# A change to a kernel

A Trainium2 kernel in Tile for eight cores. Each change is traced through the code before it is run; then its result is given, and at the end why.

## The inputs

From the reference program:

~~~python
kernel_name = 'mk_macaron_d1_jaxref_r4_9c28f5'
~~~

The reference program's inputs, by name, type and shape, before any split over the cores:

~~~text
L0_attn_x: bfloat16 [2, 2048, 256]
L0_attn_Wq: bfloat16 [256, 256]
L0_attn_Wk: bfloat16 [256, 256]
L0_attn_Wv: bfloat16 [256, 256]
L0_attn_bv: bfloat16 [256]
L0_attn_Wo: bfloat16 [256, 256]
L0_attn_bo: bfloat16 [256]
L0_ffn_W_fc: bfloat16 [1024, 256]
L0_ffn_W_proj: bfloat16 [256, 1024]
~~~

## The kernel

This version passes the check below.

~~~python
import ml_dtypes
import numpy as np
import concourse.bass as bass
from concourse import mybir
BF = mybir.dt.bfloat16
F32 = mybir.dt.float32
OP = mybir.AluOpType
ACT = mybir.ActivationFunctionType
AX = mybir.AxisListType
GB = 3
E = 256
NF = 1024
EPS = 1e-5
EXP_SCALE = 0.25
def input_shard_spec():
    return {}
def _spike_thresholds():
    beta, thr, steps = 0.9, 1.0, 5
    def count(y):
        m, n = 0.0, 0
        for _ in range(steps):
            reset = 1.0 if m > thr else 0.0
            m = beta * m + y - reset * thr
            n += 1 if m > thr else 0
        return n
    out = []
    for k in range(steps):
        lo, hi = 0.0, 4.0
        for _ in range(200):
            mid = 0.5 * (lo + hi)
            if count(mid) > k:
                hi = mid
            else:
                lo = mid
        out.append(float(lo))
    return out
def _rope_tables():
    d = np.arange(128) % 16
    inv = 1.0 / 10000.0 ** ((d // 2 * 2).astype(np.float64) / 16.0)
    tab = np.zeros((8, 128, 2, 2, 128), np.float32)
    sgn = np.where(d % 2 == 0, -1.0, 1.0)
    for r in range(8):
        for hf in range(2):
            pos = 1024 * hf + 128 * r + np.arange(128)
            ang = (pos[None, :].astype(np.float32) * inv[:, None].astype(np.float32)).astype(np.float64)
            tab[r, :, hf, 0, :] = np.cos(ang)
            tab[r, :, hf, 1, :] = np.sin(ang) * sgn[:, None]
    return tab.reshape(8 * 128, 512)
def kernel(tc, ins, outs):
    nc = tc.nc
    THR = _spike_thresholds()
    x_d, wq_d, wk_d, wv_d = ins["L0_attn_x"], ins["L0_attn_Wq"], ins["L0_attn_Wk"], ins["L0_attn_Wv"]
    bv_d, wo_d, bo_d = ins["L0_attn_bv"], ins["L0_attn_Wo"], ins["L0_attn_bo"]
    wfc_d, wpj_d = ins["L0_ffn_W_fc"], ins["L0_ffn_W_proj"]
    out_d = outs[0]
    rope_d = nc.inline_tensor(_rope_tables(), name="rope_tab")
    ident_d = nc.inline_tensor(np.eye(128).astype(ml_dtypes.bfloat16), name="ident_tab")
    pid = nc.sync.partition_id()
    import contextlib
    es = contextlib.ExitStack()
    with es:
        cst = es.enter_context(tc.tile_pool(name="cst", bufs=1))
        wk = es.enter_context(tc.tile_pool(name="wk", bufs=3))
        pp = es.enter_context(tc.tile_pool(name="pp", bufs=5))
        ps_s = es.enter_context(tc.tile_pool(name="ps_s", bufs=2, space=bass.MemoryType.PSUM))
        ps_a = es.enter_context(tc.tile_pool(name="ps_a", bufs=1, space=bass.MemoryType.PSUM))
        ps_m = es.enter_context(tc.tile_pool(name="ps_m", bufs=7 - 2 * GB, space=bass.MemoryType.PSUM))
        xs = {}
        for b in range(2):
            for hf in range(2):
                xs[b, hf] = cst.tile([128, E], BF, name=f"x_{b}_{hf}")
        def load_x(b, hf):
            nc.sync.dma_start(out=xs[b, hf][:], in_=x_d[b, bass.ds(pid * 128 + 1024 * hf, 128), :])
        ident = cst.tile([128, 128], BF, name="ident")
        wfc = cst.tile([128, 8, E], BF, name="wfc")
        wpj = cst.tile([128, 2, NF], BF, name="wpj")
        wqkv = cst.tile([128, 3, 2, E], BF, name="wqkv")
        rope = cst.tile([128, 2, 2, 128], F32, name="rope")
        wo = cst.tile([128, 2, E], BF, name="wo")
        bvr = cst.tile([1, E], BF, name="bvr")
        bo_t = cst.tile([128, E], BF, name="bo_t")
        nc.scalar.dma_start(out=ident[:], in_=ident_d[:, :])
        nc.scalar.dma_start(out=wfc[:, 0:4, :], in_=wfc_d[0:512, :].rearrange("(t p) e -> p t e", p=128))
        nc.scalar.dma_start(out=wfc[:, 4:8, :], in_=wfc_d[512:1024, :].rearrange("(t p) e -> p t e", p=128))
        nc.scalar.dma_start(out=wpj[:], in_=wpj_d[:, :].rearrange("(t p) e -> p t e", p=128))
        load_x(0, 0)
        load_x(0, 1)
        for i, w in enumerate((wq_d, wk_d, wv_d)):
            nc.sync.dma_start(out=wqkv[:, i, :, :], in_=w[:, :].rearrange("(t p) e -> p t e", p=128))
        nc.sync.dma_start(
            out=rope[:].rearrange("p a b c -> p (a b c)"), in_=rope_d[bass.ds(pid * 128, 128), :]
        )
        nc.sync.dma_start(out=bvr[:], in_=bv_d[:].rearrange("(o e) -> o e", o=1))
        nc.sync.dma_start(out=wo[:], in_=wo_d[:, :].rearrange("(t p) e -> p t e", p=128))
        nc.sync.dma_start(out=bo_t[:], in_=bo_d[:].rearrange("(o e) -> o e", o=1).to_broadcast([128, E]))
        load_x(1, 0)
        load_x(1, 1)
        mhalf = cst.tile([128, 1], F32, name="mhalf")
        nc.gpsimd.memset(mhalf[:], -0.5)
        LAST = (1, 1)
        qkr, vr, orv, gat = {}, {}, {}, {}
        for b in range(2):
            for hf in range(2):
                qkr[b, hf] = cst.tile([128, 8, 256], BF, name=f"qkr_{b}_{hf}")
                vr[b, hf] = cst.tile([16, 8, 2, 128], BF, name=f"vr_{b}_{hf}")
                if (b, hf) == LAST:
                    for n in range(2):
                        gat[b, hf, n] = cst.tile([64, 8, E], BF, name=f"gat_{b}_{hf}_{n}")
                else:
                    gat[b, hf, 0] = cst.tile([128, 8, E], BF, name=f"gat_{b}_{hf}")
                for c in range(2):
                    orv[b, hf, c] = cst.tile([128, 8, 32], F32, name=f"orv_{b}_{hf}_{c}")
        vaug = {}
        for b in range(2):
            for hf in range(2):
                vaug[b, hf] = cst.tile([128, 8, 2, 32], BF, name=f"vaug_{b}_{hf}")
                nc.gpsimd.memset(vaug[b, hf][:], 1.0)
        shared = [t[:] for g in (qkr, vr, orv, gat) for t in g.values()]
        cc = es.enter_context(
            tc.collective(replica_groups=[list(range(8))], shared_outs=shared, sems=20)
        )
        sem_i = [0]
        def next_sem():
            s = cc.sems[sem_i[0]]
            sem_i[0] += 1
            return s
        front_mode = [True]
        def scratch(dt, cols):
            n = 2048 // (4 if dt == F32 else 2)
            if cols <= n and not front_mode[0]:
                return ps_m.tile([128, n], dt, tag="m", name="pm")
            return ps_s.tile([128, GB * n], dt, tag="s", name="psb")
        es.enter_context(tc.manual_schedule())
        wfcT = cst.tile([128, 2, NF], BF, name="wfcT")
        wpjT = cst.tile([128, 8, E], BF, name="wpjT")
        wT = cst.tile([128, 3, 2, 2, 128], BF, name="wT")
        wTr = cst.tile([128, 2, 2, 2, 128], BF, name="wTr")
        woT = cst.tile([128, 2, E], BF, name="woT")
        woc = cst.tile([128, 2, 2, 128], BF, name="woc")
        bv_t = cst.tile([128, 2], F32, name="bv_t")
        bvp = cst.tile([1, 2, 128], BF, name="bvp")
        one = cst.tile([1, 1], BF, name="one")
        def w_fc(hh):
            ps = scratch(BF, 2048)
            for eh in range(2):
                for f in range(4):
                    o = (eh * 4 + f) * 128
                    nc.tensor.transpose(ps[:, o : o + 128], wfc[:, 4 * hh + f, 128 * eh : 128 * eh + 128], ident[:])
            nc.scalar.copy(wfcT[:, 0, 512 * hh : 512 * hh + 512], ps[:, 0:512])
            nc.vector.tensor_copy(wfcT[:, 1, 512 * hh : 512 * hh + 512], ps[:, 512:1024])
        def w_pj(hh):
            ps = scratch(BF, 2048)
            for f in range(4):
                for dh in range(2):
                    o = (f * 2 + dh) * 128
                    ft = 4 * hh + f
                    nc.tensor.transpose(ps[:, o : o + 128], wpj[:, dh, 128 * ft : 128 * ft + 128], ident[:])
            src = ps[:, 0:1024].rearrange("p (t e) -> p t e", t=4)
            (nc.vector.tensor_copy if hh else nc.scalar.copy)(wpjT[:, 4 * hh : 4 * hh + 4, :], src)
        def w_qkv(i):
            ps = scratch(BF, 512)
            for eh in range(2):
                for hh in range(2):
                    o = (eh * 2 + hh) * 128
                    nc.tensor.transpose(ps[:, o : o + 128], wqkv[:, i, hh, 128 * eh : 128 * eh + 128], ident[:])
            for eh in range(2):
                src = ps[:, eh * 256 : eh * 256 + 256].rearrange("p (S u d) -> p u S d", S=8, u=2)
                dst = wT[:, i, eh, :, :].rearrange("p u (S d) -> p u S d", S=8)
                (nc.vector.tensor_copy if eh else nc.scalar.copy)(dst, src)
            if i < 2:
                s = wT[:, i, :, :, :].rearrange("p a u (h two) -> p (a u h) two", two=2)
                t = wTr[:, i, :, :, :].rearrange("p a u (h two) -> p (a u h) two", two=2)
                nc.gpsimd.tensor_copy(t[:, :, 0], s[:, :, 1])
                nc.gpsimd.tensor_copy(t[:, :, 1], s[:, :, 0])
        def w_bv():
            nc.vector.memset(one[:], 1.0)
            nc.vector.tensor_copy(
                bvp[:].rearrange("p u (S d) -> p u S d", S=8), bvr[:].rearrange("p (S u d) -> p u S d", S=8, u=2)
            )
            ps = scratch(F32, 2)
            for u in range(2):
                nc.tensor.matmul(ps[:, u : u + 1], bvp[:, u, :], one[:], start=True, stop=True)
            nc.vector.tensor_copy(bv_t[:], ps[:, 0:2])
        def w_o():
            wov = wo[:].rearrange("p t (S u d) -> p t u S d", S=8, u=2)
            for t in range(2):
                nc.gpsimd.tensor_copy(woc[:, t, :, :].rearrange("p u (S d) -> p u S d", S=8), wov[:, t])
            ps = scratch(BF, 512)
            for u in range(2):
                for t in range(2):
                    o = (u * 2 + t) * 128
                    nc.tensor.transpose(ps[:, o : o + 128], woc[:, t, u, :], ident[:])
            nc.vector.tensor_copy(woT[:].rearrange("p u e -> p (u e)"), ps[:, 0:512])
        def layer_norm(src, p0, n, out):
            rows = slice(p0, p0 + n)
            st = wk.tile([128, 6], F32, tag="st", name="st")
            mv = wk.tile([128, 2], F32, tag="mv", name="mv")
            rs = wk.tile([128, 2], F32, tag="rs", name="rs")
            xn = wk.tile([128, E], BF, tag="xn", name="xn")
            xnT = wk.tile([128, 2, 128], BF, tag="xnT", name="xnT")
            nc.vector.bn_stats(st[rows], src[rows])
            nc.vector.bn_aggr(mv[rows], st[rows])
            nc.vector.tensor_scalar_add(rs[rows, 0:1], mv[rows, 1:2], EPS)
            nc.gpsimd.tensor_tensor(rs[rows, 1:2], rs[rows, 0:1], mhalf[rows], op=OP.pow)
            yield 1
            nc.vector.tensor_scalar(
                xn[rows], src[rows], scalar1=mv[rows, 0:1], scalar2=rs[rows, 1:2], op0=OP.subtract, op1=OP.mult
            )
            pt = scratch(BF, 256)
            for eh in range(2):
                nc.tensor.transpose(
                    pt[:, 128 * eh : 128 * eh + n], xn[rows, 128 * eh : 128 * eh + 128], ident[rows, rows]
                )
            nc.vector.tensor_copy(
                xnT[:, :, 0:n], pt[:, 0:256].rearrange("p (a b) -> p a b", a=2)[:, :, 0:n]
            )
            out.append(xnT)
            yield 1
        def ffn(xnT, p0, n, resid, dst, idle):
            rows = slice(p0, p0 + n)
            h = wk.tile([128, 8, 128], BF, tag="h", name="h")
            r = wk.tile([128, 8, 128], BF, tag="r", name="r")
            for half in range(2):
                pf = scratch(F32, 512)
                for f4 in range(4):
                    ft = half * 4 + f4
                    for eh in range(2):
                        nc.tensor.matmul(
                            pf[:, f4 * n : f4 * n + n],
                            wfcT[:, eh, 128 * ft : 128 * ft + 128],
                            xnT[:, eh, 0:n],
                            start=eh == 0,
                            stop=eh == 1,
                        )
                rr = r[:, half * 4 : half * 4 + 4, 0:n]
                hh = h[:, half * 4 : half * 4 + 4, 0:n]
                pv = pf[:, 0 : 4 * n].rearrange("p (a b) -> p a b", a=4)
                if idle:
                    nc.scalar.activation(rr, pv, ACT.Relu)
                    nc.vector.tensor_mul(hh, rr, rr)
                else:
                    nc.vector.tensor_scalar_max(rr, pv, 0.0)
                    nc.gpsimd.tensor_mul(hh, rr, rr)
                yield 1
            py = scratch(F32, 512)
            for ft in range(8):
                nc.tensor.matmul(
                    py[rows, 0:E], h[:, ft, 0:n], wpjT[:, ft, :], start=ft == 0, stop=ft == 7
                )
                if ft == 3 and not idle:
                    yield 1
            cnt = wk.tile([128, E], F32, tag="cnt", name="cnt")
            nc.vector.tensor_scalar(cnt[rows], py[rows, 0:E], scalar1=THR[0], scalar2=None, op0=OP.is_gt)
            for t in THR[1:]:
                nc.vector.scalar_tensor_tensor(
                    cnt[rows], py[rows, 0:E], t, cnt[rows], op0=OP.is_gt, op1=OP.add
                )
            nc.vector.scalar_tensor_tensor(dst[rows], cnt[rows], 0.1, resid[rows], op0=OP.mult, op1=OP.add)
            yield 2
        x1s = {}
        def stage1(b, hf, front):
            x = xs[b, hf]
            x1 = cst.tile([128, E], F32, name=f"x1_{b}_{hf}")
            o = []
            yield from layer_norm(x, 0, 128, o)
            yield from ffn(o[0], 0, 128, x, x1, front)
            yield from layer_norm(x1, 0, 128, o)
            xnT = o[1]
            t1 = wk.tile([128, 4, 128], BF, tag="t1", name="t1")
            t2 = wk.tile([128, 4, 128], BF, tag="t2", name="t2")
            qks = wk.tile([128, 2, 2, 128], BF, tag="qks", name="qks")
            for k, (w, tt) in enumerate(((wT, t1), (wTr, t2))):
                pt = scratch(F32, 512)
                for i in range(2):
                    for u in range(2):
                        c = (i * 2 + u) * 128
                        for eh in range(2):
                            nc.tensor.matmul(
                                pt[:, c : c + 128], w[:, i, eh, u, :], xnT[:, eh, :], start=eh == 0, stop=eh == 1
                            )
                tab = rope[:, hf, k, :].unsqueeze(1).to_broadcast([128, 4, 128])
                nc.vector.tensor_mul(tt[:], pt[:, 0:512].rearrange("p (a b) -> p a b", a=4), tab)
                if k == 0:
                    yield 1
            nc.vector.tensor_add(
                qks[:].rearrange("p u i t -> p i u t"),
                t1[:].rearrange("p (i u) t -> p i u t", i=2),
                t2[:].rearrange("p (i u) t -> p i u t", i=2),
            )
            sem = next_sem()
            inc = 0
            for rep in range(2):
                for u in range(2):
                    g = 32 * (2 * rep + u)
                    inc += cc.remote_dma_broadcast_einops(
                        qkr[b, hf][g : g + 16, :, :],
                        qks[:, u, :, :].rearrange("p i t -> p (i t)"),
                        remote_sem=sem,
                        rearrange="R (S d) f -> S d R f",
                    )
            yield 1
            pv = scratch(F32, 256)
            vs = wk.tile([128, 2, 128], BF, tag="vs", name="vs")
            for u in range(2):
                for eh in range(2):
                    nc.tensor.matmul(
                        pv[:, u * 128 : u * 128 + 128], wT[:, 2, eh, u, :], xnT[:, eh, :], start=eh == 0, stop=eh == 1
                    )
            for u in range(2):
                nc.vector.tensor_scalar_add(vs[:, u, :], pv[:, u * 128 : u * 128 + 128], bv_t[:, u : u + 1])
            inc += cc.remote_dma_broadcast_einops(
                vr[b, hf][:], vs[:], remote_sem=sem, rearrange="R (S d) u f -> S d R u f"
            )
            cc.wait_inc(sem, inc, acquire=[qkr[b, hf][:], vr[b, hf][:]])
            nc.gpsimd.tensor_tensor(x1[:], x1[:], bo_t[:], op=OP.add)
            x1s[b, hf] = x1
            yield 3
            pvt = scratch(BF, 256)
            for j in range(8):
                for u in range(2):
                    c = (j * 2 + u) * 16
                    nc.tensor.transpose(pvt[:, c : c + 16], vr[b, hf][0:16, j, u, :], ident[0:16, 0:16])
            nc.vector.tensor_copy(
                vaug[b, hf][:, :, :, 0:16], pvt[:, 0:256].rearrange("p (j u d) -> p j u d", j=8, u=2)
            )
        def stage2(b, hf, ns, idle):
            p0, m = 64 * ns[0], 64 * len(ns)
            onT = wk.tile([128, 2, 128], BF, tag="onT", name="onT")
            for k, n in enumerate(ns):
                ov = orv[b, hf, n][:].rearrange("p (a x) i -> p a x i", x=2)
                rd = wk.tile([128, 4, 32], F32, tag="rd", name="rd")
                nc.vector.reciprocal(rd[:], ov[:, :, 1, :])
                nc.vector.tensor_mul(
                    onT[:, :, 64 * k : 64 * k + 64].rearrange("p u (n i) -> p u n i", n=2),
                    ov[:, :, 0, :].rearrange("p (u n) i -> p u n i", u=2),
                    rd[:].rearrange("p (u n) i -> p u n i", u=2),
                )
                yield 1
            rows = slice(p0, p0 + m)
            po = scratch(F32, 256)
            for u in range(2):
                nc.tensor.matmul(po[rows, 0:E], onT[:, u, 0:m], woT[:, u, :], start=u == 0, stop=u == 1)
            x2 = wk.tile([128, E], F32, tag="x2", name="x2")
            nc.vector.tensor_add(x2[rows], po[rows, 0:E], x1s[b, hf][rows])
            o = []
            yield from layer_norm(x2, p0, m, o)
            ot = wk.tile([128, E], BF, tag="ot", name="ot")
            yield from ffn(o[0], p0, m, x2, ot, idle)
            sem = next_sem()
            key = (b, hf, ns[0])
            inc = cc.remote_dma_broadcast_einops(gat[key][:], ot[rows], remote_sem=sem, repeat="R p f -> S p R f")
            cc.wait_inc(sem, inc, acquire=[gat[key][:]])
            nc.sync.dma_start(
                out=out_d[b, 1024 * hf : 1024 * hf + 1024, :].rearrange("(R p) e -> p R e", p=128)[rows],
                in_=gat[key][:],
            )
        def unit_groups(hf):
            k0 = 8 * hf
            bank = {}
            for u in range(2):
                bank["A", u] = [(k0, u, 0, 0)]
                bank["B", u] = [(k0 + 1, u, 1, 0), (k0 + 7, u, 7, 448)]
                bank["C", u] = [(k0 + 2, u, 2, 0), (k0 + 6, u, 6, 384)]
                bank["D", u] = [(k0 + 3, u, 3, 0), (k0 + 5, u, 5, 320)]
                bank["E", u] = [(k0 + 4, u, 4, 0)]
            dg = [[("A", 0), ("A", 1), ("B", 0)], [("B", 1), ("C", 0), ("C", 1)], [("D", 0), ("D", 1)], [("E", 0), ("E", 1)]]
            groups = [([bank[k] for k in g], True) for g in dg]
            full = [[(kb, u, 0, 0)] for kb in range(8 * hf) for u in range(2)]
            groups += [(full[i : i + GB], False) for i in range(0, len(full), GB)]
            return groups
        KR = 16
        accs = ps_a.tile([128, 2, 256], F32, tag="acc", name="accs")
        class Unit:
            def __init__(self, k, b, hf, n):
                self.b, self.hf, self.n = b, hf, n
                self.acc = accs[:, k % 2, :]
                self.groups = unit_groups(hf)
                self.first = {0: True, 1: True}
                self.left = [sum(it[1] == u for g, _ in self.groups for bk in g for it in bk) for u in range(2)]
        def scores(un, g):
            sc = ps_s.tile([128, GB * 512], F32, tag="s", name="sc")
            qt = qkr[un.b, un.hf]
            used = set()
            for bi, bank in enumerate(g):
                u = bank[0][1]
                rt = u if u not in used else u + 2
                used.add(rt)
                for kb, _, S0, off in bank:
                    o = bi * 512 + off
                    nc.tensor.matmul(
                        sc[:, o : o + 64 * (8 - S0)],
                        qkr[un.b, kb // 8][32 * rt : 32 * rt + KR, kb % 8, 128:256],
                        qt[32 * rt : 32 * rt + KR, S0:8, 64 * un.n : 64 * un.n + 64],
                        start=True,
                        stop=True,
                    )
            return sc
        def expo(un, g, diag, sc):
            P = pp.tile([128, GB, 512], BF, tag="P", name="P")
            nb = len(g)
            w = 256 if g[0][0][2] == 4 else 512
            nc.scalar.activation(
                P[:, 0:nb, 0:w],
                sc[:].rearrange("p (a c) -> p a c", a=GB)[:, 0:nb, 0:w],
                ACT.Exp,
                scale=EXP_SCALE,
            )
            if diag:
                def mask(v, c):
                    nc.gpsimd.affine_select(
                        out=v, in_=v, pattern=[[0, c], [1, 64]], compare_op=OP.is_ge,
                        fill=0.0, base=64 * un.n, channel_multiplier=-1,
                    )
                mask(P[:, 0:nb, 0:64], nb)
                offs = [(bi, bk[1][3]) for bi, bk in enumerate(g) if len(bk) > 1]
                while offs:
                    bi, o = offs.pop(0)
                    c = 1
                    while offs and offs[0] == (bi + c, o):
                        offs.pop(0)
                        c += 1
                    mask(P[:, bi : bi + c, o : o + 64], c)
            return P
        def pv(un, g, P):
            for bi, bank in enumerate(g):
                for kb, u, S0, off in bank:
                    nS = 8 - S0
                    Pv = P[:, bi, off : off + 64 * nS].rearrange("p (S nh i) -> p nh S i", nh=2, i=32)
                    un.left[u] -= 1
                    for nh in range(2):
                        q = (u * 2 + nh) * 32
                        nc.tensor.matmul(
                            un.acc[q : q + 32, 32 * S0 : 256],
                            vaug[un.b, kb // 8][:, kb % 8, u, :],
                            Pv[:, nh],
                            start=un.first[u],
                            stop=un.left[u] == 0,
                            tile_position=(0, q),
                        )
                    un.first[u] = False
        def send_acc(un):
            os_ = wk.tile([128, 256], F32, tag="os", name="os")
            nc.vector.tensor_copy(os_[:], un.acc)
            sem = next_sem()
            key = (un.b, un.hf, un.n)
            inc = cc.remote_dma_broadcast_einops(
                orv[key][:],
                os_[:].rearrange("p (S i) -> p S i", S=8),
                remote_sem=sem,
                rearrange="R (a d) S i -> S (R d) a i",
                sizes={"a": 8, "d": 16},
            )
            cc.wait_inc(sem, inc, acquire=[orv[key][:]])
        ja = stage1(0, 0, True)
        jb = stage1(0, 1, True)
        next(ja)
        w_fc(0)
        w_fc(1)
        next(ja)
        next(jb)
        w_pj(0)
        w_pj(1)
        next(ja)
        next(jb)
        next(ja)
        w_qkv(0)
        w_qkv(1)
        next(ja)
        next(jb)
        w_qkv(2)
        w_bv()
        w_o()
        for _ in range(5):
            next(ja)
            next(jb)
        for _ in ja:
            pass
        for _ in jb:
            pass
        front_mode[0] = False
        order = [(0, 0, 0), (0, 0, 1), (0, 1, 0), (0, 1, 1), (1, 0, 0), (1, 0, 1), (1, 1, 0), (1, 1, 1)]
        units = [Unit(k, *o) for k, o in enumerate(order)]
        steps = [(un, gi) for un in units for gi in range(len(un.groups))]
        LAG = 2
        N = len(steps)
        starts = [
            (0, stage1(1, 0, False)),
            (8, stage1(1, 1, False)),
            (14, stage2(0, 0, [0, 1], False)),
            (31, stage2(0, 1, [0, 1], False)),
            (39, stage2(1, 0, [0, 1], False)),
            (47, stage2(1, 1, [0], False)),
        ]
        jobs = []
        scs, Ps = {}, {}
        def do_scores(i):
            un, gi = steps[i]
            scs[i] = scores(un, un.groups[gi][0])
        def do_pv(i):
            un, gi = steps[i]
            pv(un, un.groups[gi][0], Ps.pop(i))
            if gi == len(un.groups) - 1:
                send_acc(un)
        do_scores(0)
        for i in range(N):
            un, gi = steps[i]
            g, diag = un.groups[gi]
            if i + 1 < N:
                do_scores(i + 1)
            Ps[i] = expo(un, g, diag, scs.pop(i))
            if i >= LAG:
                do_pv(i - LAG)
            while starts and starts[0][0] <= i:
                jobs.append([i, starts.pop(0)[1]])
            for job in list(jobs):
                if job[0] <= i:
                    try:
                        job[0] = i + next(job[1])
                    except StopIteration:
                        jobs.remove(job)
        for i in range(N - LAG, N):
            do_pv(i)
        for job in jobs:
            for _ in job[1]:
                pass
        for _ in stage2(1, 1, [1], True):
            pass
~~~

## The check

Each version is built for the chip and then run in the instruction-level simulator with its race detector on. The run must end, and the outputs must be finite and agree with the reference within bounds. A version can fail by a data race, a semaphore race, a deadlock, NaN or inf, wrong values, a read of memory that it has not written, or a refusal by the build. The simulator fills memory that was never written with NaN and refuses most reads of bytes that still belong to an earlier tile. Tile gives a tile its slot at its first write; tiles of one tag take their slots in the order in which the code first writes them, while other ready work may be reordered; a deadlock over slots is found when the kernel is built.

## Change 1, to the kernel above

~~~diff
--- before.py
+++ after.py
@@ -35,16 +35,15 @@
         out.append(float(lo))
     return out
 def _rope_tables():
-    d = np.arange(128) % 16
-    inv = 1.0 / 10000.0 ** ((d // 2 * 2).astype(np.float64) / 16.0)
+    h = np.arange(128) % 8
+    inv = 1.0 / 10000.0 ** ((2 * h).astype(np.float64) / 16.0)
     tab = np.zeros((8, 128, 2, 2, 128), np.float32)
-    sgn = np.where(d % 2 == 0, -1.0, 1.0)
     for r in range(8):
         for hf in range(2):
             pos = 1024 * hf + 128 * r + np.arange(128)
             ang = (pos[None, :].astype(np.float32) * inv[:, None].astype(np.float32)).astype(np.float64)
             tab[r, :, hf, 0, :] = np.cos(ang)
-            tab[r, :, hf, 1, :] = np.sin(ang) * sgn[:, None]
+            tab[r, :, hf, 1, :] = np.sin(ang)
     return tab.reshape(8 * 128, 512)
 def kernel(tc, ins, outs):
     nc = tc.nc
@@ -79,6 +78,8 @@
         wo = cst.tile([128, 2, E], BF, name="wo")
         bvr = cst.tile([1, E], BF, name="bvr")
         bo_t = cst.tile([128, E], BF, name="bo_t")
+        bo10 = cst.tile([128, E], F32, name="bo10")
+        x10 = {k: cst.tile([128, E], F32, name=f"x10_{k[0]}_{k[1]}") for k in xs}
         nc.scalar.dma_start(out=ident[:], in_=ident_d[:, :])
         nc.scalar.dma_start(out=wfc[:, 0:4, :], in_=wfc_d[0:512, :].rearrange("(t p) e -> p t e", p=128))
         nc.scalar.dma_start(out=wfc[:, 4:8, :], in_=wfc_d[512:1024, :].rearrange("(t p) e -> p t e", p=128))
@@ -115,6 +116,8 @@
             for hf in range(2):
                 vaug[b, hf] = cst.tile([128, 8, 2, 32], BF, name=f"vaug_{b}_{hf}")
                 nc.gpsimd.memset(vaug[b, hf][:], 1.0)
+        for k in qkr:
+            nc.vector.memset(qkr[k][:], 0.0)
         shared = [t[:] for g in (qkr, vr, orv, gat) for t in g.values()]
         cc = es.enter_context(
             tc.collective(replica_groups=[list(range(8))], shared_outs=shared, sems=20)
@@ -124,24 +127,27 @@
             s = cc.sems[sem_i[0]]
             sem_i[0] += 1
             return s
-        front_mode = [True]
+        front_mode = [0]
         def scratch(dt, cols):
             n = 2048 // (4 if dt == F32 else 2)
-            if cols <= n and not front_mode[0]:
-                return ps_m.tile([128, n], dt, tag="m", name="pm")
-            return ps_s.tile([128, GB * n], dt, tag="s", name="psb")
+            if front_mode[0] is not None:
+                front_mode[0] += 1
+                if front_mode[0] % 3:
+                    return ps_s.tile([128, GB * n], dt, tag="s", name="psb")
+            return ps_m.tile([128, n], dt, tag="m", name="pm")
+        accs = ps_a.tile([128, 2, 256], F32, tag="acc", name="accs")
         es.enter_context(tc.manual_schedule())
         wfcT = cst.tile([128, 2, NF], BF, name="wfcT")
         wpjT = cst.tile([128, 8, E], BF, name="wpjT")
-        wT = cst.tile([128, 3, 2, 2, 128], BF, name="wT")
-        wTr = cst.tile([128, 2, 2, 2, 128], BF, name="wTr")
+        wqk = cst.tile([128, 2, 2, 2, 128], BF, name="wqk")
+        wv = cst.tile([128, 2, 2, 128], BF, name="wv")
         woT = cst.tile([128, 2, E], BF, name="woT")
         woc = cst.tile([128, 2, 2, 128], BF, name="woc")
         bv_t = cst.tile([128, 2], F32, name="bv_t")
         bvp = cst.tile([1, 2, 128], BF, name="bvp")
         one = cst.tile([1, 1], BF, name="one")
         def w_fc(hh):
-            ps = scratch(BF, 2048)
+            ps = scratch(BF, 1024)
             for eh in range(2):
                 for f in range(4):
                     o = (eh * 4 + f) * 128
@@ -149,7 +155,7 @@
             nc.scalar.copy(wfcT[:, 0, 512 * hh : 512 * hh + 512], ps[:, 0:512])
             nc.vector.tensor_copy(wfcT[:, 1, 512 * hh : 512 * hh + 512], ps[:, 512:1024])
         def w_pj(hh):
-            ps = scratch(BF, 2048)
+            ps = scratch(BF, 1024)
             for f in range(4):
                 for dh in range(2):
                     o = (f * 2 + dh) * 128
@@ -164,14 +170,16 @@
                     o = (eh * 2 + hh) * 128
                     nc.tensor.transpose(ps[:, o : o + 128], wqkv[:, i, hh, 128 * eh : 128 * eh + 128], ident[:])
             for eh in range(2):
-                src = ps[:, eh * 256 : eh * 256 + 256].rearrange("p (S u d) -> p u S d", S=8, u=2)
-                dst = wT[:, i, eh, :, :].rearrange("p u (S d) -> p u S d", S=8)
-                (nc.vector.tensor_copy if eh else nc.scalar.copy)(dst, src)
-            if i < 2:
-                s = wT[:, i, :, :, :].rearrange("p a u (h two) -> p (a u h) two", two=2)
-                t = wTr[:, i, :, :, :].rearrange("p a u (h two) -> p (a u h) two", two=2)
-                nc.gpsimd.tensor_copy(t[:, :, 0], s[:, :, 1])
-                nc.gpsimd.tensor_copy(t[:, :, 1], s[:, :, 0])
+                src = ps[:, eh * 256 : eh * 256 + 256]
+                if i < 2:
+                    src = src.rearrange("p (S u h two) -> p two u S h", S=8, u=2, two=2)
+                    for par in range(2):
+                        nc.scalar.copy(wqk[:, i, eh, par, :].rearrange("p (u S h) -> p u S h", u=2, S=8), src[:, par])
+                else:
+                    nc.scalar.copy(
+                        wv[:, eh, :, :].rearrange("p u (S d) -> p u S d", S=8),
+                        src.rearrange("p (S u d) -> p u S d", S=8, u=2),
+                    )
         def w_bv():
             nc.vector.memset(one[:], 1.0)
             nc.vector.tensor_copy(
@@ -191,7 +199,7 @@
                     o = (u * 2 + t) * 128
                     nc.tensor.transpose(ps[:, o : o + 128], woc[:, t, u, :], ident[:])
             nc.vector.tensor_copy(woT[:].rearrange("p u e -> p (u e)"), ps[:, 0:512])
-        def layer_norm(src, p0, n, out):
+        def layer_norm(src, p0, n, out, eps):
             rows = slice(p0, p0 + n)
             st = wk.tile([128, 6], F32, tag="st", name="st")
             mv = wk.tile([128, 2], F32, tag="mv", name="mv")
@@ -200,7 +208,7 @@
             xnT = wk.tile([128, 2, 128], BF, tag="xnT", name="xnT")
             nc.vector.bn_stats(st[rows], src[rows])
             nc.vector.bn_aggr(mv[rows], st[rows])
-            nc.vector.tensor_scalar_add(rs[rows, 0:1], mv[rows, 1:2], EPS)
+            nc.vector.tensor_scalar_add(rs[rows, 0:1], mv[rows, 1:2], eps)
             nc.gpsimd.tensor_tensor(rs[rows, 1:2], rs[rows, 0:1], mhalf[rows], op=OP.pow)
             yield 1
             nc.vector.tensor_scalar(
@@ -249,62 +257,59 @@
                 )
                 if ft == 3 and not idle:
                     yield 1
-            cnt = wk.tile([128, E], F32, tag="cnt", name="cnt")
-            nc.vector.tensor_scalar(cnt[rows], py[rows, 0:E], scalar1=THR[0], scalar2=None, op0=OP.is_gt)
-            for t in THR[1:]:
+            cur = resid
+            for t in THR:
                 nc.vector.scalar_tensor_tensor(
-                    cnt[rows], py[rows, 0:E], t, cnt[rows], op0=OP.is_gt, op1=OP.add
+                    dst[rows], py[rows, 0:E], t, cur[rows], op0=OP.is_gt, op1=OP.add
                 )
-            nc.vector.scalar_tensor_tensor(dst[rows], cnt[rows], 0.1, resid[rows], op0=OP.mult, op1=OP.add)
+                cur = dst
             yield 2
         x1s = {}
         def stage1(b, hf, front):
             x = xs[b, hf]
             x1 = cst.tile([128, E], F32, name=f"x1_{b}_{hf}")
             o = []
-            yield from layer_norm(x, 0, 128, o)
-            yield from ffn(o[0], 0, 128, x, x1, front)
-            yield from layer_norm(x1, 0, 128, o)
+            yield from layer_norm(x, 0, 128, o, EPS)
+            yield from ffn(o[0], 0, 128, x10[b, hf], x1, front)
+            yield from layer_norm(x1, 0, 128, o, 100.0 * EPS)
             xnT = o[1]
-            t1 = wk.tile([128, 4, 128], BF, tag="t1", name="t1")
-            t2 = wk.tile([128, 4, 128], BF, tag="t2", name="t2")
+            t1 = wk.tile([128, 2, 2, 128], BF, tag="t1", name="t1")
+            t2 = wk.tile([128, 2, 2, 128], BF, tag="t2", name="t2")
             qks = wk.tile([128, 2, 2, 128], BF, tag="qks", name="qks")
-            for k, (w, tt) in enumerate(((wT, t1), (wTr, t2))):
-                pt = scratch(F32, 512)
+            pt = scratch(F32, 512)
+            for par in range(2):
                 for i in range(2):
-                    for u in range(2):
-                        c = (i * 2 + u) * 128
-                        for eh in range(2):
-                            nc.tensor.matmul(
-                                pt[:, c : c + 128], w[:, i, eh, u, :], xnT[:, eh, :], start=eh == 0, stop=eh == 1
-                            )
+                    c = (par * 2 + i) * 128
+                    for eh in range(2):
+                        nc.tensor.matmul(
+                            pt[:, c : c + 128], wqk[:, i, eh, par, :], xnT[:, eh, :], start=eh == 0, stop=eh == 1
+                        )
+            for k, tt in enumerate((t1, t2)):
                 tab = rope[:, hf, k, :].unsqueeze(1).to_broadcast([128, 4, 128])
-                nc.vector.tensor_mul(tt[:], pt[:, 0:512].rearrange("p (a b) -> p a b", a=4), tab)
-                if k == 0:
-                    yield 1
-            nc.vector.tensor_add(
-                qks[:].rearrange("p u i t -> p i u t"),
-                t1[:].rearrange("p (i u) t -> p i u t", i=2),
-                t2[:].rearrange("p (i u) t -> p i u t", i=2),
-            )
+                nc.vector.tensor_mul(
+                    tt[:].rearrange("p a i t -> p (a i) t"), pt[:, 0:512].rearrange("p (a t) -> p a t", a=4), tab
+                )
+            nc.vector.tensor_sub(qks[:, 0], t1[:, 0], t2[:, 1])
+            nc.vector.tensor_add(qks[:, 1], t1[:, 1], t2[:, 0])
             sem = next_sem()
             inc = 0
             for rep in range(2):
                 for u in range(2):
-                    g = 32 * (2 * rep + u)
-                    inc += cc.remote_dma_broadcast_einops(
-                        qkr[b, hf][g : g + 16, :, :],
-                        qks[:, u, :, :].rearrange("p i t -> p (i t)"),
-                        remote_sem=sem,
-                        rearrange="R (S d) f -> S d R f",
-                    )
+                    for par in range(2):
+                        g = 32 * (2 * rep + u) + 8 * par
+                        inc += cc.remote_dma_broadcast_einops(
+                            qkr[b, hf][g : g + 8, :, :],
+                            qks[64 * u : 64 * u + 64, par, :, :].rearrange("p i t -> p (i t)"),
+                            remote_sem=sem,
+                            rearrange="R (S h) f -> S h R f",
+                        )
             yield 1
             pv = scratch(F32, 256)
             vs = wk.tile([128, 2, 128], BF, tag="vs", name="vs")
             for u in range(2):
                 for eh in range(2):
                     nc.tensor.matmul(
-                        pv[:, u * 128 : u * 128 + 128], wT[:, 2, eh, u, :], xnT[:, eh, :], start=eh == 0, stop=eh == 1
+                        pv[:, u * 128 : u * 128 + 128], wv[:, eh, u, :], xnT[:, eh, :], start=eh == 0, stop=eh == 1
                     )
             for u in range(2):
                 nc.vector.tensor_scalar_add(vs[:, u, :], pv[:, u * 128 : u * 128 + 128], bv_t[:, u : u + 1])
@@ -312,7 +317,7 @@
                 vr[b, hf][:], vs[:], remote_sem=sem, rearrange="R (S d) u f -> S d R u f"
             )
             cc.wait_inc(sem, inc, acquire=[qkr[b, hf][:], vr[b, hf][:]])
-            nc.gpsimd.tensor_tensor(x1[:], x1[:], bo_t[:], op=OP.add)
+            nc.gpsimd.tensor_tensor(x1[:], x1[:], bo10[:], op=OP.add)
             x1s[b, hf] = x1
             yield 3
             pvt = scratch(BF, 256)
@@ -341,11 +346,17 @@
             for u in range(2):
                 nc.tensor.matmul(po[rows, 0:E], onT[:, u, 0:m], woT[:, u, :], start=u == 0, stop=u == 1)
             x2 = wk.tile([128, E], F32, tag="x2", name="x2")
-            nc.vector.tensor_add(x2[rows], po[rows, 0:E], x1s[b, hf][rows])
+            nc.vector.scalar_tensor_tensor(
+                x2[rows], po[rows, 0:E], 10.0, x1s[b, hf][rows], op0=OP.mult, op1=OP.add
+            )
             o = []
-            yield from layer_norm(x2, p0, m, o)
+            yield from layer_norm(x2, p0, m, o, 100.0 * EPS)
             ot = wk.tile([128, E], BF, tag="ot", name="ot")
-            yield from ffn(o[0], p0, m, x2, ot, idle)
+            yield from ffn(o[0], p0, m, x2, x2, idle)
+            if idle:
+                nc.scalar.mul(ot[rows], x2[rows], 0.1)
+            else:
+                nc.vector.tensor_scalar_mul(ot[rows], x2[rows], 0.1)
             sem = next_sem()
             key = (b, hf, ns[0])
             inc = cc.remote_dma_broadcast_einops(gat[key][:], ot[rows], remote_sem=sem, repeat="R p f -> S p R f")
@@ -368,8 +379,7 @@
             full = [[(kb, u, 0, 0)] for kb in range(8 * hf) for u in range(2)]
             groups += [(full[i : i + GB], False) for i in range(0, len(full), GB)]
             return groups
-        KR = 16
-        accs = ps_a.tile([128, 2, 256], F32, tag="acc", name="accs")
+        KR = 32
         class Unit:
             def __init__(self, k, b, hf, n):
                 self.b, self.hf, self.n = b, hf, n
@@ -377,8 +387,10 @@
                 self.groups = unit_groups(hf)
                 self.first = {0: True, 1: True}
                 self.left = [sum(it[1] == u for g, _ in self.groups for bk in g for it in bk) for u in range(2)]
-        def scores(un, g):
+        def scores(un, g, fill):
             sc = ps_s.tile([128, GB * 512], F32, tag="s", name="sc")
+            for _ in range(fill):
+                nc.tensor.matmul(sc[:, 0:512], ident[:], wfcT[:, 0, 0:512], start=True, stop=True)
             qt = qkr[un.b, un.hf]
             used = set()
             for bi, bank in enumerate(g):
@@ -451,40 +463,57 @@
                 sizes={"a": 8, "d": 16},
             )
             cc.wait_inc(sem, inc, acquire=[orv[key][:]])
+        def warm(n):
+            for _ in range(n):
+                nc.tensor.matmul(
+                    accs[:].rearrange("p a b -> p (a b)"), ident[:], wfcT[:, 0, 0:512], start=True, stop=True
+                )
         ja = stage1(0, 0, True)
         jb = stage1(0, 1, True)
         next(ja)
         w_fc(0)
         w_fc(1)
+        nc.scalar.mul(x10[0, 0][:], xs[0, 0][:], 10.0)
+        next(ja)
+        next(ja)
         next(ja)
         next(jb)
         w_pj(0)
         w_pj(1)
-        next(ja)
-        next(jb)
+        warm(2)
         next(ja)
         w_qkv(0)
         w_qkv(1)
-        next(ja)
         next(jb)
         w_qkv(2)
+        nc.scalar.mul(x10[0, 1][:], xs[0, 1][:], 10.0)
+        next(jb)
+        next(jb)
+        warm(3)
+        next(ja)
+        warm(4)
+        next(ja)
+        warm(3)
         w_bv()
+        next(ja)
+        next(ja)
+        nc.scalar.mul(bo10[:], bo_t[:], 10.0)
+        nc.scalar.mul(x10[1, 0][:], xs[1, 0][:], 10.0)
+        nc.scalar.mul(x10[1, 1][:], xs[1, 1][:], 10.0)
         w_o()
-        for _ in range(5):
-            next(ja)
-            next(jb)
+        next(jb)
+        warm(8)
         for _ in ja:
             pass
-        for _ in jb:
-            pass
-        front_mode[0] = False
+        front_mode[0] = None
         order = [(0, 0, 0), (0, 0, 1), (0, 1, 0), (0, 1, 1), (1, 0, 0), (1, 0, 1), (1, 1, 0), (1, 1, 1)]
         units = [Unit(k, *o) for k, o in enumerate(order)]
         steps = [(un, gi) for un in units for gi in range(len(un.groups))]
         LAG = 2
         N = len(steps)
         starts = [
-            (0, stage1(1, 0, False)),
+            (0, jb),
+            (1, stage1(1, 0, False)),
             (8, stage1(1, 1, False)),
             (14, stage2(0, 0, [0, 1], False)),
             (31, stage2(0, 1, [0, 1], False)),
@@ -493,20 +522,22 @@
         ]
         jobs = []
         scs, Ps = {}, {}
-        def do_scores(i):
+        def do_scores(i, fill=0):
             un, gi = steps[i]
-            scs[i] = scores(un, un.groups[gi][0])
+            scs[i] = scores(un, un.groups[gi][0], fill)
         def do_pv(i):
             un, gi = steps[i]
             pv(un, un.groups[gi][0], Ps.pop(i))
             if gi == len(un.groups) - 1:
                 send_acc(un)
         do_scores(0)
+        busy = True
         for i in range(N):
             un, gi = steps[i]
             g, diag = un.groups[gi]
             if i + 1 < N:
-                do_scores(i + 1)
+                do_scores(i + 1, 0 if busy else 2)
+            busy = False
             Ps[i] = expo(un, g, diag, scs.pop(i))
             if i >= LAG:
                 do_pv(i - LAG)
@@ -514,6 +545,7 @@
                 jobs.append([i, starts.pop(0)[1]])
             for job in list(jobs):
                 if job[0] <= i:
+                    busy = True
                     try:
                         job[0] = i + next(job[1])
                     except StopIteration:
~~~

### Trace

1. The diff in order:
 - `_rope_tables`: frequency index is `p % 8`, sine unsigned.
 - `bo10`, `x10`: five new [128,256] F32 tiles in `cst`.
 - `qkr` memset to 0 on VectorE before `tc.collective`.
 - `scratch`: a counter sends every third front tile to `ps_m`, and all later tiles to `ps_m`. `accs` is created earlier.
 - `wqk`/`wv` replace `wT`/`wTr`; `w_qkv` copies change.
 - `layer_norm` takes `eps`; `ffn` drops `cnt` and accumulates into `dst`; the residual is scaled by 10.
 - `stage1`: one `pt`, one yield fewer, eight q/k broadcasts, `bo10` added to `x1`.
 - `stage2`: projection times 10, output times 0.1.
 - `KR` is 32; `scores` gets `fill`; `warm` is new.
 - Front order and `starts` are rewritten.

2. Rope. The q/k partition is now `(u S h)`, so `p % 8` is h and 2h/16 is the old exponent. `t1` holds cosine products and `t2` sine products, with `par` outermost. `qks[:,0] = t1[:,0] - t2[:,1]` is e·cos − o·sin, and `qks[:,1] = t1[:,1] + t2[:,0]` is o·cos + e·sin. The `wqk` copy splits column `(S u h two)` into `two u S h`, which matches. q and k share the even-then-odd order, so their dot product is unchanged.

3. q/k sends with `KR = 32`. Does the longer contraction read unwritten rows? For rep 0, u 1, par 1, g = 32 + 8 = 40, rows 40 to 47. For rep 1, u 1, par 1, g = 104, rows 104 to 111. Each quadrant receives rows 0 to 15, and rows 16 to 31 come from `nc.vector.memset(qkr[k][:], 0.0)`. Both operands are zero there, so the scores are unchanged. The source `qks[64*u : 64*u+64, par]` has S·h = 64 partitions. How the collective orders peers' writes behind this memset lies inside `tc.collective`, whose lines are left out; the printed order places the memset before it.

4. Scaling by 10. `x10` plus the five comparisons gives 10(x + 0.1·count), and `100.0 * EPS` keeps the normalised values equal. `stage2` adds `po*10` to `x1s`, and the final 0.1 restores the scale. In-place use of `x2` as `resid` and `dst` is elementwise with aligned operands, and PSUM supplies only one tensor input. The arithmetic closes, provided the scaled tiles exist when read.

5. Writers of `x10`. `x10[0,0]` is written after `w_fc(1)`; its reader is `ja`'s fifth segment. `x10[0,1]` is written before `next(jb)` number 3, and the reader is number 5. `x10[1,0]` and `x10[1,1]` are written before the main loop. All are in time.

6. Writer of `bo10`. The only write is `nc.scalar.mul(bo10[:], bo_t[:], 10.0)` in the front. The reader is `nc.gpsimd.tensor_tensor(x1[:], x1[:], bo10[:], op=OP.add)`, just before `yield 3`. Which comes first? The yields of `stage1` with `front` true are:
 - LN1: 1 (statistics), 2 (`xnT`);
 - ffn: 3, 4 (halves), 5 (`yield 2`; the `ft == 3` yield is off since `idle` is true);
 - LN2: 6, 7;
 - 8 after the q/k sends, with the old `if k == 0: yield 1` removed;
 - 9 is `yield 3`, after the V send, `cc.wait_inc` and the `bo10` add.

7. The calls of `next(ja)`: one at the start (1); three after `x10[0,0]` (2, 3, 4); one after `warm(2)` (5); one after `warm(3)` (6); one after `warm(4)` (7); two after `w_bv()` (8, 9). Only then comes the `bo10` multiplication. As a check, the old code had ten yields and ten `next(ja)` calls, so the counting agrees.
 Call 9 therefore traces the GpSimd add before any instruction writes `bo10`. Dependencies are taken from program order, so the later multiplication becomes a write after that read and cannot supply it. `bo_t` is loaded by DMA, but `bo10` is a different tile. The read concerns bytes nobody has written, on every schedule. The sum would enter `x1s[0,0]` and the first output block.

8. PSUM capacity. `ps_s` is 2 × 3 banks, `ps_a` 1, `ps_m` 7 − 6 = 1: eight banks. Largest front requests are 1024 BF or 512 F32, exactly one bank. Each front tile is written and evacuated within one segment, so rotation among three slots does not hold a tile across a yield.

9. `ps_m` in the main loop, with one slot. A `stage1(…, False)` job holds `py` across its `ft == 3` yield. `jb` enters the loop after five calls: i=0 gives yield 6, i=1 yield 7, i=2 yield 8, i=3 yield 9 (`yield 3`), so it resumes at i=6. `stage1(1,0)` starts at i=1: 1, 2 LN; 3, 4 halves; i=5 the first four `py` matmuls, then a yield to i=6.
 At i=6 `jb` is earlier in `jobs`, so its `pvt` transposes are written before `py`'s last four matmuls and its vector reads. Does that lock? `pvt` needs the single slot, `py` frees it only after later TensorE instructions. In code order on TensorE this is a cycle. If ready `py` matmuls may pass the waiting transposes, it resolves. `manual_schedule`'s rule is not printed, so this is a possible deadlock; it also lies later in the program than step 7.

10. `warm` and `fill`. `warm` writes `accs` from `ident` and `wfcT`, both written by then; no unit has begun accumulating. Unit 0's bank "A" covers columns 0 to 255 with `start`, in every quadrant over both u and nh, so nothing of the fill survives in those columns; the Trainium skill on PSUM says such a start clears the written-bits of the whole bank in those quadrants. `fill` writes `sc[:, 0:512]`, and the score matmuls in the first bank start afresh over what `expo` uses.

11. Remaining places. Semaphores: 4 for stage1, 8 for accumulators, 5 for `stage2`, 17 of 20. `inc` sums eight q/k sends and one V send before one wait. GpSimd handles only SBUF in the add, as the Trainium skill on PSUM demands. SBUF grows by 5 KiB of F32 tiles less `wTr` (2 KiB) and `cnt` (3 KiB), so nothing net.

12. Weighing. The `bo10` read before its only write is certain and comes first in program order. The `ps_m` cycle at i=6 depends on the scheduling rule. The first fault's direct form is a read of never-written memory. The forecast is a failure of that kind.

Verdict before the run: it reads memory that it has not written, or goes out of bounds (chance of passing: 3 in 100).

### Result

The version deadlocked.

~~~text
concourse.bass_interp.DeadlockException: Deadlock detected!
Tile pm_681 (needed by I-682, InstMatmult from kernel.py::327) is waiting for a slot of tag 'm' of pool 'ps_m' (bufs=1); all of that tag's slots are held by pm_661.
If the tiles on a line above must be live at the same time, raise bufs= for their tag or give some of them another tag.
Core 0, ins I-683, InstMatmult from kernel.py::327 deadlocked waiting for instruction I-682, InstMatmult from kernel.py::327 to start in instruction I-683
Core 0, ins I-684, InstMatmult from kernel.py::327 deadlocked waiting for instruction I-683, InstMatmult from kernel.py::327 to start in instruction I-684
Core 0, ins I-686, InstMatmult from kernel.py::327 deadlocked waiting for instruction I-684, InstMatmult from kernels/tile_own_c
~~~

## Trying a fix

Step 9 holds: `pm_681`, first written at line 327, is `jb`'s `pvt`; `pm_661` is `stage1(1, 0)`'s open `py`. `stage1(1, 1)` and `stage2(0, 0)` collide likewise at i=21. One extra step before `pvt` parts both pairs; step 7's `bo10` needs its writer first.

~~~diff
--- before.py
+++ after.py
@@ -320,5 +320,5 @@
             nc.gpsimd.tensor_tensor(x1[:], x1[:], bo10[:], op=OP.add)
             x1s[b, hf] = x1
-            yield 3
+            yield 4
             pvt = scratch(BF, 256)
             for j in range(8):
@@ -496,7 +496,7 @@
         warm(3)
         w_bv()
-        next(ja)
-        next(ja)
         nc.scalar.mul(bo10[:], bo_t[:], 10.0)
+        next(ja)
+        next(ja)
         nc.scalar.mul(x10[1, 0][:], xs[1, 0][:], 10.0)
         nc.scalar.mul(x10[1, 1][:], xs[1, 1][:], 10.0)
~~~

The `pvt` segments now fall at i=7, 15 and 22, while `py` stays open over 5 to 6, 12 to 13, 20 to 21, 37 to 38, 45 to 46 and 52 to 53, so none meet. `vaug[0, 1]` is first read at i=10, after its write. `bo10` is written before call 9. The remaining risk is the `qkr` memset beside peers' writes, or a fault in the 64-partition sends; neither looks likely. Chance of passing: 82 in 100.

The patched version passed the check.

The run confirms that the build's deadlock is gone and that the check passes; the patched version was not run on a chip. The patch cures both slot collisions by timing: each `pvt` segment inside the loop is traced one step later, at i = 7, 15 and 22, and nothing else of the change is given up. Other places to mend are the times in `starts` or the yield at `ft == 3`. The collision at i = 21 and the `bo10` move were not tested alone.

## Why change 1 failed

The rule that decides the case comes from the code and the message: `ps_m` has `7 - 2 * GB` = 1 slot, each TensorE instruction waits for its predecessor to start, and a tile held across a yield is freed only by readers after its last matmul. No other job may therefore write a tile of that tag before the holder resumes.

In the kernel before the change, `jb` was drained before the loop, and the six holds across that yield (i = 4 to 5, 12 to 13, 20 to 21, 37 to 38, 45 to 46, 52 to 53) met no other job.

The build stops while the instructions are being ordered, so no program exists and nothing reaches a chip.

The trace in hindsight. Step 9 found the exact cycle, then downgraded it: "this is a possible deadlock; it also lies later in the program than step 7". Step 12 repeated that ranking. Step 9 left open whether ready `py` matmuls might pass the transposes, although `tc.manual_schedule()` was entered above this code and the message shows TensorE order being kept. The position in the program is the wrong measure: the check states that a slot deadlock is found when the kernel is built, while nothing printed says that the build would find step 7's read.

Step 9 also stopped at the first meeting. With one yield fewer in `stage1`, the `pvt` of `stage1(1, 1)` moved from i = 22 to i = 21, where `stage2(0, 0)` still holds `py`.

Steps 6 and 7 recount the `stage1` of the change correctly: nine `next(ja)` calls trace the `bo10` add before `bo10` is written. It is a real further fault, hidden by the build stopping first; its own outcome was not run. The patched version does not have it, since its write stands before the eighth `next(ja)`.

The bytes in step 11 and the semaphore count of 17 also hold.

To carry over. When a change lets another generator run in a loop sharing a one-slot pool, or takes a yield away from one, list each yield at which a tile is half accumulated and check which job runs next under the kept order. Rank a build-time slot cycle above a fault that only a run can show.
